# A change to a kernel

A Trainium2 kernel in Tile. Each change is traced through the code before it is run; then its result is given, and at the end why.

## The inputs

From the reference program:

~~~python
kernel_name = 'mk_adj_resnorm_d2_adj_1024_38a92d'
def setup_inputs(seed: int = 0):
    np.random.seed(seed)
    _w = jnp.asarray
    def _rec_inputs():
        import jax
        import jax.numpy as jnp
        _gk = jax.random.key(seed)
        x = -0.0003929 + 0.9999 * jax.random.normal(jax.random.fold_in(_gk, 1), (32, 512, 1024), jnp.float32)
        _w = (1.0 + jnp.arange(512, dtype=jnp.float32)) ** -0.5
        _w = _w / _w.mean()
        _pij = jnp.clip(0.0625 * _w[:, None] * _w[None, :], 0.0, 1.0)
        _a = jax.random.uniform(jax.random.fold_in(_gk, 2), (512, 512)) < _pij
        _a = jnp.logical_or(_a, jnp.swapaxes(_a, -1, -2))
        _a = jnp.logical_or(_a, jnp.eye(512, dtype=bool))
        _af = _a.astype(jnp.float32)
        _af = _af * jax.random.uniform(jax.random.fold_in(_gk, 3), (512, 512), jnp.float32, 0.05, 0.198159)
        adj = _af
        return x, adj
    x, adj = _rec_inputs()
    def _L0_gnn_setup():
        import jax, jax.numpy as jnp
        import numpy as np
        NEG_SLOPE = 0.01
        key = jax.random.key(seed)
        k1, k2, k3, k4, k5 = jax.random.split(key, 5)
        B, C, N, O = (32, 512, 1024, 512)
        x = jax.random.normal(k1, (B, C, N), dtype=jnp.float32)
        wq = jax.random.normal(k2, (C,), dtype=jnp.float32) * (1.0 / np.sqrt(C))
        wk = jax.random.normal(k3, (C,), dtype=jnp.float32) * (1.0 / np.sqrt(C))
        wm = jax.random.normal(k4, (O, C), dtype=jnp.float32) * (1.0 / np.sqrt(C))
        bm = jax.random.normal(k5, (O,), dtype=jnp.float32) * 0.01
        return {'x': x, 'wq': wq, 'wk': wk, 'wm': wm, 'bm': bm}
    _L0_gnn_all = _L0_gnn_setup()
    _L0_gnn_in = {k: v for k, v in _L0_gnn_all.items() if k in ('wq', 'wk', 'bm', )}
    del _L0_gnn_all
    def _L1_gnn_setup():
        import jax, jax.numpy as jnp
        import numpy as np
        DIM = 199
        K_HOP = 3
        def _khop_support(n, k):
            A = np.eye(n, dtype=np.float64)
            idx = np.arange(n)
            A[idx, (idx + 1) % n] = 1.0
            A[(idx + 1) % n, idx] = 1.0
            S = np.linalg.matrix_power(A, k)
            return (S > 0).astype(np.float32)
        key = jax.random.key(seed)
        kx, kk = jax.random.split(key)
        batch, n, f = (256, DIM, 1024)
        x = jax.random.normal(kx, (batch, n, f), dtype=jnp.float32)
        support = jnp.asarray(_khop_support(n, K_HOP))
        limit = float(np.sqrt(6.0 / (n + n)))
        kernel = jax.random.uniform(kk, (n, n), minval=-limit, maxval=limit, dtype=jnp.float32)
        bias = jnp.zeros((f,), dtype=jnp.float32)
        return {'x': x, 'support': support, 'kernel': kernel, 'bias': bias}
    _L1_gnn_all = _L1_gnn_setup()
    _L1_gnn_in = {k: v for k, v in _L1_gnn_all.items() if k in ('bias', )}
    del _L1_gnn_all
    return {
        "x": x,
        "adj": adj,
        "L0_gnn_wq": _L0_gnn_in["wq"],
        "L0_gnn_wk": _L0_gnn_in["wk"],
        "L0_gnn_bm": _L0_gnn_in["bm"],
        "L1_gnn_bias": _L1_gnn_in["bias"],
    }
~~~

## The kernel

This version passes the check below.

~~~python
from contextlib import ExitStack
import concourse.bass as bass
import concourse.tile as tile
from concourse import mybir
from concourse.masks import make_identity
from concourse._compat import with_exitstack
F32 = mybir.dt.float32
BF16 = mybir.dt.bfloat16
I8 = mybir.dt.int8
U32 = mybir.dt.uint32
AF = mybir.ActivationFunctionType
ALU = mybir.AluOpType
AX = mybir.AxisListType
NEG_SLOPE = 0.01
EPS = 1e-5
TINY = 2.0**-126
FAR = -1e30
@with_exitstack
def gat_gcn_resnorm_kernel(
    ctx: ExitStack,
    tc: tile.TileContext,
    x: bass.AP,
    adj: bass.AP,
    wq: bass.AP,
    wk: bass.AP,
    bm: bass.AP,
    bias: bass.AP,
    out: bass.AP,
):
    nc = tc.nc
    P = 128
    B, C, N = x.shape
    CT = C // P
    NT = N // P
    H = 512
    NH = N // H
    CE = C // 2 + 1
    ZW = C + 2
    ZB = ZW + 1
    SC = 32.0
    G = P // 2
    RH = 60
    R = 2 * RH
    NB = N // R + 1
    LAST = N - (NB - 1) * R
    TL = 48
    NS = 2 * ((NB - 1) * RH + TL)
    const = ctx.enter_context(tc.tile_pool(name="const", bufs=1))
    tpool = ctx.enter_context(tc.tile_pool(name="tpool", bufs=1))
    small = ctx.enter_context(tc.tile_pool(name="small", bufs=3))
    single = ctx.enter_context(tc.tile_pool(name="single", bufs=1))
    ps = ctx.enter_context(tc.tile_pool(name="ps", bufs=1, space=bass.MemoryType.PSUM))
    dram = ctx.enter_context(tc.tile_pool(name="dram", bufs=1, space=bass.MemoryType.DRAM))
    ident = const.tile([P, P], F32, name="ident")
    make_identity(nc, ident)
    mhalf = const.tile([P, 1], F32, name="mhalf")
    nc.vector.memset(mhalf, -0.5)
    adj_sb = const.tile([P, CT, C], F32, name="adj_sb")
    nc.sync.dma_start(out=adj_sb, in_=adj.rearrange("(r p) c -> p r c", p=P))
    xall = const.tile([P, 3, CT, N], F32, name="x")
    yall = const.tile([P, CT, N], F32, name="y")
    vall = const.tile([P, CT, N], F32, name="v")
    vec = vall[0 : 3 * CT, CT - 1, 0:P]
    for i, a in enumerate((wq, wk, bm)):
        nc.scalar.dma_start(
            out=vec[i * CT : (i + 1) * CT, :], in_=a.rearrange("(t p) -> t p", p=P)
        )
    nbm = const.tile([P, CT], F32, name="nbm")
    seeds = const.tile([P, 2, H], BF16, name="seeds")
    nc.vector.memset(seeds, 0.0)
    ones = const.tile([P, 1], BF16, name="ones")
    nc.vector.memset(ones, 1.0)
    tri = const.tile([P, 2, G], F32, name="tri")
    nc.vector.memset(tri, 1.0)
    for half in range(2):
        p0 = half * G
        nc.gpsimd.affine_select(
            out=tri[p0 : p0 + G, 0, :], in_=tri[p0 : p0 + G, 0, :], pattern=[[-2, G]],
            compare_op=ALU.is_ge, fill=0.0, base=half * RH, channel_multiplier=1,
        )
        nc.gpsimd.affine_select(
            out=tri[p0 : p0 + G, 1, :], in_=tri[p0 : p0 + G, 1, :], pattern=[[2, G]],
            compare_op=ALU.is_ge, fill=0.0, base=-2 - half * RH, channel_multiplier=-1,
        )
    nc.vector.memset(tri[:, :, 0:1], 1.0)
    for row, i in ((0, 0), (G, 1)):
        nc.vector.memset(tri[row : row + 1, i, :], 1.0)
        nc.vector.memset(tri[row : row + 1, 1 - i, :], 0.0)
    el = const.tile([P, 2], F32, name="el")
    nc.vector.memset(el[:, 0:1], 1.0)
    nc.vector.memset(el[:, 1:2], NEG_SLOPE)
    nc.vector.memset(el[0:1, :], 0.0)
    nc.vector.memset(el[G : G + 1, :], 0.0)
    nel = const.tile([P, 2], F32, name="nel")
    nc.vector.tensor_scalar(nel, el, -1.0, None, ALU.mult)
    first = const.tile([P, 2 * N - P], BF16, name="first")
    nc.vector.memset(first, TINY)
    nc.gpsimd.affine_select(
        out=first, in_=first, pattern=[[-1, 2 * N - P]], compare_op=ALU.is_ge,
        fill=0.0, base=N - P - 1, channel_multiplier=1,
    )
    zrow = const.tile([P, NT, ZW], F32, name="zrow")
    zs = const.tile([P, NB, ZB], F32, name="zs")
    nc.vector.memset(zs, 0.0)
    nc.vector.memset(zs[:, :, 0:1], FAR)
    nc.vector.memset(zs[:, :, C + 1 : ZW], 1.0)
    for row in (0, G):
        nc.vector.memset(zs[row : row + 1, :, C + 1 : ZW], 0.0)
    xs, vs = {}, {}
    for b in range(B):
        xs[b] = xall[:, b % 3]
        vs[b] = vall if b < B - 2 else xall[:, (b - 1) % 3]
    def load(b, ct):
        nc.sync.dma_start(out=xs[b][:, ct, :], in_=x[b, ct * P : (ct + 1) * P, :])
    for b in range(3):
        for ct in range(CT):
            load(b, ct)
        if b == 1:
            nc.sync.dma_start(out=yall[:, 0], in_=bias.partition_broadcast(P))
    tdb = [dram.tile([3 * NS, ZW], F32, name=f"td{i}", tag=f"td{i}") for i in range(2)]
    for td in tdb:
        nc.sync.dma_start(
            out=td.rearrange("(s u) c -> s u c", u=3)[N:NS, 0, :], in_=zs[P + N - NS : P, 0, 0:ZW]
        )
        odd = td.rearrange("(s w u) c -> s w (u c)", w=2, u=3)
        for r in range(0, NS // 2, P):
            n = min(P, NS // 2 - r)
            nc.sync.dma_start(
                out=odd[r : r + n, 0, ZW : 3 * ZW].rearrange("p (j c) -> p j c", j=2)[:, :, 0:1],
                in_=zs[0:n, 0:2, 1:2],
            )
            nc.sync.dma_start(
                out=odd[r : r + n, 1, ZW : 3 * ZW].rearrange("p (j c) -> p j c", j=2),
                in_=zs[0:n, 0:2, 0:ZW],
            )
    wb = const.tile([P, 7, CT // 2, CE], F32, name="wb")
    w1 = adj_sb
    left, right = slice(0, CE), slice(CE, ZW)
    def bank(tag, shape, name):
        return ps.tile(shape, F32, name=name, tag=tag)
    pts = {}
    def turn_vectors(b):
        pt = pts["v"] = bank("T", [P, N], "pt_v")
        nc.tensor.transpose(pt[:, 0 : 3 * CT], vec, ident[0 : 3 * CT, 0 : 3 * CT])
    def keep_vectors(b):
        pt = pts["v"]
        for i in range(2):
            nc.vector.tensor_copy(wb[:, 2 * i + 1, :, 0], pt[:, 2 * i : 2 * i + 2])
            nc.vector.tensor_copy(wb[:, 2 * i, :, CE - 1], pt[:, CT + 2 * i : CT + 2 * i + 2])
        nc.vector.tensor_scalar(nbm, pt[:, 2 * CT : 3 * CT], -1.0, None, ALU.mult)
    def turn_weights(b, ct):
        pt = pts[ct] = bank("ABCT"[ct], [P, C], f"pt_{ct}")
        for ot in range(CT):
            nc.tensor.transpose(
                pt[:, ot * P : (ot + 1) * P], adj_sb[:, ot, ct * P : (ct + 1) * P], ident
            )
    def keep_weights(b, ct, right):
        pt, i = pts[ct], 2 * (ct // 2)
        if right:
            nc.scalar.copy(wb[:, i + 1, ct % 2, 1:CE], pt[:, 0 : C // 2])
        else:
            nc.vector.tensor_copy(wb[:, i, ct % 2, 0 : CE - 1], pt[:, C // 2 : C])
    def differ(b, i):
        to, of, less = ((4, 1, 0), (5, 3, 4), (6, 2, 5), (1, 3, 1))[i]
        nc.vector.tensor_tensor(wb[:, to], wb[:, of], wb[:, less], ALU.subtract)
    def seed_bias(b, i):
        part = yall[:, 1, 0:H].bitcast(BF16)
        b0 = yall[:, 0]
        if i == 0:
            nc.vector.tensor_tensor(b0[:, H:N], b0[:, H:N], b0[:, 0:H], ALU.subtract)
        nc.vector.tensor_copy(part, b0)
        row = 32 * i
        nc.vector.tensor_copy(
            seeds[row : row + 1].rearrange("p h c -> p (h c)"), part[row : row + 1]
        )
        if i < 2:
            nc.vector.tensor_tensor(b0, b0, part, ALU.subtract)
    lo, hi = slice(0, H), slice(H, N)
    C2 = C // 2
    ws = const.tile([P, 3, CT // 2, C2], F32, name="ws")
    a11, a12 = w1[:, 0 : CT // 2, 0:C2], w1[:, CT // 2 : CT, 0:C2]
    a21, a22 = w1[:, 0 : CT // 2, C2:C], w1[:, CT // 2 : CT, C2:C]
    def square_weights(b, i):
        if i == 0:
            nc.vector.scalar_tensor_tensor(w1, adj_sb, SC, adj_sb, ALU.mult, ALU.mult)
        elif i == 1:
            for ct in range(CT):
                w = w1[:, ct, ct * P : (ct + 1) * P]
                nc.vector.scalar_tensor_tensor(w, ident, SC, w, ALU.mult, ALU.add)
        else:
            to, of, more, op = (
                (ws[:, 0], a21, a22, ALU.add), (ws[:, 1], ws[:, 0], a11, ALU.subtract),
                (ws[:, 2], a12, ws[:, 1], ALU.subtract), (a21, a11, a21, ALU.subtract),
            )[i - 2]
            nc.vector.tensor_tensor(to, of, more, op)
    quarters = {
        "A11": a11, "A12": a12, "A22": a22,
        "S1": ws[:, 0], "S2": ws[:, 1], "S3": a21, "S4": ws[:, 2],
    }
    lq = const.tile([P, 2 * NB * G], F32, name="lq")
    lw = lq.rearrange("p (k g) -> p k g", g=G)
    rows = const.tile([P, NT, 3 * ZW], F32, name="rows")
    info = {}
    due = {}
    ops = {}
    zps = {}
    bws = {}
    qbs = {}
    junks = {}
    singles = {}
    tops = {}
    kcs = {}
    mxs = {}
    qmaxs = {}
    qs = {}
    tps = {}
    tss = {}
    owns = {}
    sums0 = {}
    def held(of, key, make):
        if key not in of:
            of[key] = make()
        return of[key]
    def one(name, shape, dtype=F32):
        return lambda b: held(
            singles, (name, b), lambda: single.tile(shape, dtype, name=f"{name}_{b}", tag=name)
        )
    ranked = one("rank", [P, NT])
    index = one("ranki", [P, NT], U32)
    signs = one("sgn", [P, NT])
    weights = one("w", [P, 2, NB])
    mixing = one("ac", [P, NT, 3])
    ratios = one("ra", [P, NT, 3])
    def junk(b):
        return held(
            junks, b,
            lambda: (
                yall[:, 1] if b < 2 else tpool.tile([P, ZW], F32, name=f"junk_{b}", tag="ts0")
            ).bitcast(I8),
        )
    halves = {
        "P1": ("A11", 0, "A"), "P2": ("A12", 2, "C"), "P3": ("S4", 3, "B"), "P4": ("A22", 6, "A"),
        "P5": ("S1", 4, "B"), "P6": ("S2", 5, "A"), "P7": ("S3", 1, "A"),
    }
    order = [
        (g, f"P{p}", i)
        for g, p in (
            (0, 2), (0, 1), (0, 5), (0, 6), (0, 3), (0, 7), (1, 2), (0, 4),
            (1, 5), (1, 1), (1, 3), (1, 6), (1, 7), (1, 4),
        )
        for i in range(2)
    ]
    NP = len(order)
    Q = 2 * P
    def side(b, g, name):
        xb = xs[b]
        if name[0] == "A":
            n, c = (int(i) - 1 for i in name[1:])
            return xb[:, 2 * c : 2 * c + 2, n * H + g * Q : n * H + (g + 1) * Q]
        i = int(name[1]) - 1
        if g == 1 and b > 2:
            return rows[:, i, :].rearrange("p (u c) -> p u c", u=3)[:, 0:3:2, 0:Q]
        of = vall if g == 1 else yall
        return of[:, 2:4, i * Q : (i + 1) * Q]
    def mix(b, g, i, by=nc.vector):
        of, op, more = {
            1: ("A21", ALU.add, "A22"), 2: ("S1", ALU.subtract, "A11"),
            3: ("A11", ALU.subtract, "A21"), 4: ("A12", ALU.subtract, "S2"),
        }[i]
        by.tensor_tensor(side(b, g, f"S{i}"), side(b, g, of), side(b, g, more), op)
    def project(b, i):
        g, name, m = order[i]
        a, w, at = halves[name]
        first = name in ("P1", "P2", "P5")
        zp = held(zps, (b, g, at), lambda: bank(at, [P, 2, H], f"zp_{at}_{b}_{g}"))
        wide = G if f"p{i}" in NARROW.split() else P
        for c in range(2):
            for n in range(0, P, wide):
                nc.tensor.matmul(
                    zp[n : n + wide, m, 0:CE],
                    side(b, g, a)[:, c, m * P + n : m * P + n + wide],
                    wb[:, w, c, :],
                    start=first and c == 0,
                    stop=c == 1,
                    skip_group_check=not first,
                )
    def keep(b, g, what):
        at, half, n, seen = {
            "p1": ("A", right, 0, False), "p5": ("B", left, 4, False),
            "u2": ("A", left, 0, False), "11": ("C", right, 0, True),
            "12": ("B", left, 0, True), "22": ("A", left, 4, True), "21": ("A", right, 4, False),
        }[what]
        to = zrow[:, n + 2 * g : n + 2 * g + 2, half]
        of = zps[b, g, at][:, :, 0:CE]
        if seen:
            nc.vector.tensor_tensor(to, of, to, ALU.add)
        else:
            nc.scalar.copy(to, of)
    def peak(b):
        tops[b] = small.tile([P, 1], F32, name=f"q8_{b}", tag="q8")
        nc.vector.tensor_reduce(tops[b], zrow[:, :, 0], AX.X, ALU.max)
    def ends(b):
        kcs[b] = small.tile([P, NT], F32, name=f"kc_{b}", tag="kc")
        nc.vector.tensor_copy(kcs[b], zrow[:, :, C + 1])
        nc.vector.memset(zrow[:, :, C + 1], 1.0)
    def spread(b):
        qb = qbs[b] = bank("T" if b > 1 else "B", [P, N], f"qb_{b}")
        for nt in range(NT):
            nc.tensor.transpose(
                qb[:, nt * P : (nt + 1) * P], zrow[:, nt, 0:1].to_broadcast([P, P]), ident
            )
    def widen(b):
        mx = mxs[b] = bank("C", [P, N], f"mx_{b}")
        nc.tensor.transpose(mx[:, 0:P], tops.pop(b).to_broadcast([P, P]), ident)
    def highest(b):
        qmax = qmaxs[b] = small.tile([P, 1], F32, name=f"qmax_{b}", tag="qmax")
        bws[b] = small.tile([P, 2], F32, name=f"bw_{b}", tag="bw")
        nc.vector.tensor_reduce(qmax, mxs.pop(b)[:, 0:P], AX.X, ALU.max)
        nc.vector.tensor_scalar(bws[b], nel, qmax, None, ALU.mult)
    def line(b):
        qs[b] = lq[:, 0:N] if b > 1 else vall[:, b]
        nc.scalar.copy(qs[b], qbs[b])
        if b < 2:
            qbs[b] = qs[b]
    def place(b, nt):
        rank, ranki = ranked(b), index(b)
        o = N - P - nt * P
        nc.vector.scalar_tensor_tensor(
            junk(b)[:, 0:N], qbs[b], zrow[:, nt, 0:1], first[:, o : o + N],
            ALU.subtract, ALU.is_lt, accum_out=rank[:, nt : nt + 1],
        )
        if nt % 2:
            nc.vector.tensor_scalar(
                ranki[:, nt - 1 : nt + 1], rank[:, nt - 1 : nt + 1], 3.0, None, ALU.mult
            )
    def send(b, nt):
        td, ranki = tdb[b % 2], index(b)
        sc = nc.gpsimd.indirect_dma_start(
            out=td[:, :],
            out_offset=bass.IndirectOffsetOnAxis(ap=ranki[:, nt : nt + 1], axis=0),
            in_=zrow[:, nt, :],
            in_offset=None,
            bounds_check=3 * N - 3,
            oob_is_err=False,
        )
        tc.declare_no_dep(sc.ins, group=f"sc_{b}", reason="ranks are distinct")
        tc.add_to_no_dep_group(f"sc_{b}", sc.ins)
    def count(b, nt):
        nc.scalar.activation(
            junk(b)[:, N : 2 * N], qs[b], AF.Sign, bias=kcs[b][:, nt : nt + 1],
            accum_out=signs(b)[:, nt : nt + 1],
        )
    def share(b):
        kc, qmax = kcs[b], qmaxs.pop(b)
        half = single.tile([P, NT], U32, name=f"half_{b}", tag="half")
        nc.vector.tensor_scalar(half, signs(b), -0.25, 0.25 * N - 0.25, ALU.mult, ALU.add)
        idx = single.tile([P, NT], U32, name=f"idx_{b}", tag="idx")
        nc.vector.tensor_scalar(idx, half, 2.0, None, ALU.mult)
        t = single.tile([P, 2, NT], F32, name=f"tk_{b}", tag="tk")
        nc.vector.tensor_scalar(t[:, 0, :], kc, qmax, 0.0, ALU.add, ALU.min)
        nc.vector.tensor_scalar(t[:, 1, :], kc, qmax, 0.0, ALU.add, ALU.max)
        tl = single.tile([P, NT], F32, name=f"tl_{b}", tag="tl")
        nc.vector.scalar_tensor_tensor(tl, t[:, 0, :], NEG_SLOPE, t[:, 1, :], ALU.mult, ALU.add)
        info[b] = idx, t, tl
    def share_exp(b):
        idx, t, tl = info[b]
        ac = mixing(b)
        nc.scalar.activation(ac[:, :, 1], t[:, 0, :], AF.Exp, scale=1.0 - NEG_SLOPE)
        nc.scalar.activation(ac[:, :, 2], t[:, 1, :], AF.Exp, scale=NEG_SLOPE - 1.0)
    def fetch(b):
        zd = tdb[b % 2].rearrange("(s u) c -> s u c", u=3)
        full = zd[0 : (NB - 1) * R, 0, :].rearrange("(j q p) c -> q p j c", q=2, p=RH)
        for half in range(2):
            r = (NB - 1) * R + half * RH
            n = min(RH, N - r)
            nc.sync.dma_start(
                out=zs[half * G + 1 : half * G + 1 + n, NB - 1, 0:ZW], in_=zd[r : r + n, 0, :]
            )
        for j0, j1 in ((0, 2), (NB - 2, NB - 1), (2, NB - 2)):
            for half in range(2):
                nc.sync.dma_start(
                    out=zs[half * G + 1 : half * G + 1 + RH, j0:j1, 0:ZW],
                    in_=full[half, :, j0:j1, :],
                )
    some_blocks = (((NB - 2, NB), (0, 2)), ((0, NB - 2), (2, NB)))
    def weigh_exp(b, part):
        for i, (j0, j1) in enumerate(some_blocks[part]):
            nc.scalar.activation(
                weights(b)[:, i, j0:j1], zs[:, j0:j1, 0], AF.Exp,
                bias=bws[b][:, i : i + 1], scale=el[:, i : i + 1],
            )
    def weigh_by(b, part, by=nc.vector):
        w = weights(b)
        for i, (j0, j1) in enumerate(some_blocks[part]):
            if part == 1:
                j0, j1 = max(j0, 1), min(j1, NB - 1)
            k = j0 - 1 if i == 0 else NB - 1 + j0
            by.tensor_tensor(
                lw[:, k : k + j1 - j0],
                tri[:, i, :].unsqueeze(1).to_broadcast([P, j1 - j0, G]),
                w[:, i, j0:j1].unsqueeze(2).to_broadcast([P, j1 - j0, G]),
                ALU.mult,
            )
        if part == 1:
            two = w.rearrange("p i j -> p (i j)")[:, 0 : 2 * NB : 2 * NB - 1]
            nc.vector.tensor_tensor(
                lw[:, 2 * NB - 2 :], tri, two.unsqueeze(2).to_broadcast([P, 2, G]), ALU.mult
            )
    def blocks(step):
        return NB - 1 - step, step
    def table(b, step):
        tp = tps[b, step] = bank("T" if step < NB - 1 else "C", [P, 2, H], f"tp_{b}_{step}")
        js = blocks(step)
        ks = (js[0] - 1 if js[0] else 2 * NB - 2, 2 * NB - 1 if js[1] == NB - 1 else NB - 1 + js[1])
        for h in range(2):
            for i, j in enumerate(js):
                nc.tensor.matmul(
                    tp[i * G : (i + 1) * G, h, 0:CE], lw[:, ks[i], :],
                    zs[:, j, 1 + h * CE : 1 + (h + 1) * CE], start=True, stop=True,
                )
    def table_out(b, step):
        if step < NB // 2:
            ts = tpool.tile([P, ZW], F32, name=f"ts_{b}_{step}", tag=f"ts{step % 2}")
        else:
            ts = zs[:, NB - 1 - step if step < NB - 1 else NB // 2 + 1, 1:ZB]
        tss[b, step] = ts
        nc.scalar.copy(ts.rearrange("p (h c) -> p h c", h=2), tps.pop((b, step))[:, :, 0:CE])
    def carry(b, step, i, by):
        ts, row, to = tss[b, step], i * G, blocks(step)[i] - 1 + 2 * i
        copy = by.copy if by is nc.scalar else by.tensor_copy
        copy(zs[row : row + 1, to, 1:ZW], ts[row : row + 1, 0 : ZW - 1])
    def table_store(b, step):
        ts = tss[b, step]
        td = tdb[b % 2].rearrange("(s w u) c -> s w u c", w=2, u=3)
        for i, j in enumerate(blocks(step)):
            n = RH if j < NB - 1 else TL
            nc.sync.dma_start(
                out=td[j * RH : j * RH + n, 0, 1 + i, 1:ZW],
                in_=ts[i * G + 1 : i * G + 1 + n, 0 : ZW - 1],
            )
    def pick(b, mt):
        nc.gpsimd.indirect_dma_start(
            out=rows[:, mt, :],
            out_offset=None,
            in_=tdb[b % 2].rearrange("(s u) c -> s (u c)", u=3),
            in_offset=bass.IndirectOffsetOnAxis(ap=info[b][0][:, mt : mt + 1], axis=0),
            bounds_check=N,
            oob_is_err=False,
        )
    rg = rows.rearrange("p k (u c) -> p k u c", u=3)
    def own(b, h):
        ks = slice(h * NT // 2, (h + 1) * NT // 2)
        t = owns[b, h] = single.tile([P, NT // 2], F32, name=f"s_{b}_{h}", tag="s")
        nc.vector.tensor_tensor(t, rg[:, ks, 0, 0], kcs[b][:, ks], ALU.add)
        nc.vector.scalar_tensor_tensor(t, t, NEG_SLOPE, t, ALU.mult, ALU.max)
        nc.vector.tensor_tensor(t, t, info[b][2][:, ks], ALU.subtract)
    def own_exp(b, h):
        ks = slice(h * NT // 2, (h + 1) * NT // 2)
        nc.scalar.activation(mixing(b)[:, ks, 0], owns.pop((b, h)), AF.Exp)
    def norm(b, h):
        ac, ra, n = mixing(b), ratios(b), NT // 2
        ks = slice(h * n, (h + 1) * n)
        den = single.tile([P, n], F32, name=f"den_{b}_{h}", tag="den")
        nc.vector.tensor_tensor(ra[:, ks], rg[:, ks, :, C + 1], ac[:, ks], ALU.mult)
        nc.vector.tensor_reduce(den, ra[:, ks], AX.X, ALU.add)
        nc.vector.reciprocal(den, den)
        nc.vector.tensor_tensor(
            ra[:, ks], ac[:, ks], den.unsqueeze(2).to_broadcast([P, n, 3]), ALU.mult
        )
    def scale(b, k):
        u = rg[:, k, 1, 1 : C + 1]
        nc.scalar.activation(u, u, AF.Copy, scale=ratios(b)[:, k, 1:2])
    def gain(b, k, i):
        u = rg[:, k, 1, 1 : C + 1]
        nc.vector.scalar_tensor_tensor(
            u, rg[:, k, i, 1 : C + 1], ratios(b)[:, k, i : i + 1], u, ALU.mult, ALU.add
        )
    turns = {0: "CACA", B - 2: "ABCA", B - 1: "TCBA"}
    def turn(b, ot):
        op = tops[b, ot] = bank(turns.get(b, "CCCC")[ot], [P, N], f"op_{b}_{ot}")
        for mt in range(NT):
            nc.tensor.transpose(
                op[:, mt * P : (mt + 1) * P], rg[:, mt, 1, 1 + ot * P : 1 + (ot + 1) * P], ident
            )
    def add(b, ot):
        sm = sums0[b, ot] = small.tile([P, 1], F32, name=f"sm_{b}_{ot}", tag="sm", bufs=2)
        nc.vector.scalar_tensor_tensor(
            yall[:, ot], tops.pop((b, ot)), nbm[:, ot : ot + 1], xs[b][:, ot], ALU.max, ALU.add,
            accum_out=sm,
        )
    def square(b, ot):
        nm, sq = (small.tile([P, 1], F32, name=f"{i}_{b}_{ot}", tag=i) for i in ("nm", "sq"))
        nc.scalar.activation(nm, sums0.pop((b, ot)), AF.Copy, scale=-1.0 / N)
        nc.scalar.activation(xs[b][:, ot], yall[:, ot], AF.Square, bias=nm, accum_out=sq)
        due[0, b, ot] = nm, sq
    def root0(b, ot):
        nm, sq = due[0, b, ot]
        r = small.tile([P, 1], F32, name=f"r_{b}_{ot}", tag="r")
        nc.gpsimd.tensor_scalar(r, sq, N * EPS, None, ALU.add)
        nc.gpsimd.tensor_tensor(r, r, mhalf, ALU.pow)
        due[0, b, ot] = nm, r
    def finish(b, ot):
        nm, r = due.pop((0, b, ot))
        nb = small.tile([P, 1], F32, name=f"nb_{b}_{ot}", tag="nb0", bufs=2)
        nc.scalar.activation(nb, nm, AF.Copy, scale=r)
        nc.scalar.activation(yall[:, ot], yall[:, ot], AF.Identity, bias=nb, scale=r)
    y1, y2 = yall[:, 0 : CT // 2], yall[:, CT // 2 : CT]
    parts = {
        "Y11": y1[:, :, lo], "Y12": y1[:, :, hi], "Y21": y2[:, :, lo], "Y22": y2[:, :, hi],
        "T3": y1[:, :, hi], "T4": y1[:, :, lo],
    }
    def part(b, name):
        if name in parts:
            return parts[name]
        i = int(name[1]) - 1
        if b < B - 2:
            u = rows[:, 5 + i, :].rearrange("p (u c) -> p u c", u=3)
            return u[:, 0:3:2, 0:H]
        return vall[:, i, :].rearrange("p (a f) -> p a f", f=H)
    def less(b, i):
        name = f"T{i}"
        of, by = {
            "T1": ("Y12", "Y11"), "T2": ("Y22", "T1"), "T3": ("Y22", "Y12"), "T4": ("Y21", "T2"),
        }[name]
        nc.vector.tensor_tensor(part(b, name), part(b, of), part(b, by), ALU.subtract)
    def seed(b, at):
        o = ops[b, at] = bank(at, [P, 2, H], f"o{at}_{b}")
        for m in range(2):
            nc.tensor.matmul(
                o[:, m, :], ones.to_broadcast([P, P]), seeds[:, "AB".index(at), :],
                start=True, stop=True,
            )
    products = (
        ("A11", "Y11", "A"), ("S1", "T1", "B"), ("S2", "T2", "A"), ("A12", "Y21", "C"),
        ("S3", "T3", "A"), ("S4", "Y22", "B"), ("A22", "T4", "A"),
    )
    NM = 2 * len(products)
    def multiply(b, i):
        (w, y, at), m = products[i // 2], i % 2
        fresh = at == "C"
        o = held(ops, (b, at), lambda: bank(at, [P, 2, H], f"o{at}_{b}"))
        for a in range(CT // 2):
            nc.tensor.matmul(
                o[:, m, :], quarters[w][:, a, m * P : (m + 1) * P],
                part(b, y)[:, a, :], start=fresh and a == 0, stop=a == CT // 2 - 1,
                skip_group_check=not fresh,
            )
    upper, lower = slice(0, CT // 2), slice(CT // 2, CT)
    names = ("p1", "p5", "u2", "11", "22", "12", "21")
    def read(b, what, m=None):
        at, of, half, seen = {
            "p1": ("A", upper, lo, False), "p5": ("B", lower, hi, False),
            "u2": ("A", upper, hi, False), "12": ("B", upper, hi, True),
            "22": ("A", lower, hi, True), "11": ("C", upper, lo, True),
            "21": ("A", lower, lo, False),
        }[what]
        to, o = vs[b][:, of, half], ops[b, at]
        if m is not None:
            to, o = to[:, m, :], o[:, m, :]
        if seen:
            nc.vector.tensor_tensor(to, o, to, ALU.add)
        else:
            nc.scalar.copy(to, o)
    def stats(b, mt):
        st = small.tile([P, NH, 6], F32, name=f"st_{b}_{mt}", tag="st")
        for h in range(NH):
            nc.vector.bn_stats(st[:, h, :], vs[b][:, mt, h * H : (h + 1) * H])
        mv = due[1, b, mt] = small.tile([P, 2], F32, name=f"mv_{b}_{mt}", tag="mv", bufs=4)
        nc.vector.bn_aggr(mv, st)
    def root(b, mt):
        mv = due[1, b, mt]
        rs = small.tile([P, 1], F32, name=f"rs_{b}_{mt}", tag="rs", bufs=4)
        nc.gpsimd.tensor_scalar(rs, mv[:, 1:2], EPS, None, ALU.add)
        nc.gpsimd.tensor_tensor(rs, rs, mhalf, ALU.pow)
        due[1, b, mt] = mv, rs
    def shift(b, mt):
        mv, rs = due[1, b, mt]
        nb = small.tile([P, 1], F32, name=f"nb1_{b}_{mt}", tag="nb")
        nc.vector.scalar_tensor_tensor(nb, mv[:, 0:1], -1.0, rs, ALU.mult, ALU.mult)
        due[1, b, mt] = rs, nb
    def apply(b, mt, by=None):
        t = vs[b][:, mt]
        rs, nb = due.pop((1, b, mt))
        if by is None:
            nc.scalar.activation(t, t, AF.Identity, bias=nb, scale=rs)
        else:
            by.tensor_scalar(t, t, rs, nb, ALU.mult, ALU.add)
    def store(b, mt):
        nc.sync.dma_start(out=out[b, mt * P : (mt + 1) * P, :], in_=vs[b][:, mt])
    parted = {}
    def half(b, mt, h):
        st = held(
            parted, mt, lambda: small.tile([P, NH, 6], F32, name=f"st_{b}_{mt}", tag="st")
        )
        nc.vector.bn_stats(st[:, h, :], vs[b][:, mt, h * H : (h + 1) * H])
    def both(b, mt):
        mv = due[1, b, mt] = small.tile([P, 2], F32, name=f"mv_{b}_{mt}", tag="mv", bufs=4)
        nc.vector.bn_aggr(mv, parted[mt])
    def apply_half(b, mt, h):
        t = vs[b][:, mt, h * H : (h + 1) * H]
        rs, nb = due[1, b, mt]
        if h == 0:
            nc.scalar.activation(t, t, AF.Identity, bias=nb, scale=rs)
        else:
            nc.vector.tensor_scalar(t, t, rs, nb, ALU.mult, ALU.add)
    def store_half(b, mt, h):
        f = slice(h * H, (h + 1) * H)
        nc.sync.dma_start(out=out[b, mt * P : (mt + 1) * P, f], in_=vs[b][:, mt, f])
    steps = {}
    def also(role, name, f, *at):
        steps[name] = role, f, at
    for i in range(NP):
        also(2, f"p{i}", project, i)
    for g in range(2):
        for what in names:
            also(2, f"k{g}{what}", keep, g, what)
        for i in range(1, 5):
            also(3 - g, f"x{g}{i}", mix, g, i)
    for name, f in (
        ("pk", peak), ("qb", spread), ("mx", widen), ("mr", highest), ("ql", line), ("en", ends),
        ("fe", fetch),
    ):
        also(2, name, f)
    for nt in range(NT):
        also(2, f"r{nt}", place, nt)
        also(2, f"c{nt}", count, nt)
        also(2, f"sd{nt}", send, nt)
        also(1, f"pi{nt}", pick, nt)
        also(nt < NT // 2, f"sc{nt}", scale, nt)
        also(0, f"ga{nt}", gain, nt, 2)
        also(0, f"gb{nt}", gain, nt, 0)
    also(1, "sh", share)
    also(1, "sx", share_exp)
    for h in range(2):
        also(1, f"wx{h}", weigh_exp, h)
        also(1, f"wb{h}", weigh_by, h)
        also(1 - h, f"oa{h}", own, h)
        also(1 - h, f"ox{h}", own_exp, h)
        also(1 - h, f"no{h}", norm, h)
    for k in range(NB):
        also(1, f"t{k}", table, k)
        also(1, f"e{k}", table_out, k)
        if k < NB - 1:
            also(1, f"cp{k}", carry, k, 0, nc.gpsimd)
            also(1, f"ca{k}", carry, k, 1, nc.scalar)
        also(1, f"ts{k}", table_store, k)
    for ot in range(CT):
        also(0, f"u{ot}", turn, ot)
        also(0, f"ad{ot}", add, ot)
        also(0, f"sq{ot}", square, ot)
        also(0, f"rt{ot}", root0, ot)
        also(0, f"y{ot}", finish, ot)
        also(3, f"ld{ot}", load, ot)
        also(0, f"T{ot + 1}", less, ot + 1)
        also(-1, f"st{ot}", stats, ot)
        also(-1, f"ro{ot}", root, ot)
        also(-1, f"sf{ot}", shift, ot)
        also(-1, f"av{ot}", apply, ot)
        also(-1, f"so{ot}", store, ot)
    also(0, "sA", seed, "A")
    also(0, "sB", seed, "B")
    for i in range(NM):
        also(0, f"m{i}", multiply, i)
    for what in names:
        also(0, f"rd{what}", read, what)
        for m in range(2):
            also(0, f"rh{what}{m}", read, what, m)
    for mt in range(CT):
        also(0, f"ag{mt}", both, mt)
        for h in range(2):
            also(0, f"hb{mt}{h}", half, mt, h)
            also(0, f"fa{mt}{h}", apply_half, mt, h)
            also(0, f"fo{mt}{h}", store_half, mt, h)
    also(0, "wv", turn_vectors)
    also(0, "wk", keep_vectors)
    for i in range(3):
        also(0, f"sb{i}", seed_bias, i)
    for i in range(CT):
        also(0, f"wt{i}", turn_weights, i)
        also(0, f"wl{i}", keep_weights, i, 0)
        also(0, f"wr{i}", keep_weights, i, 1)
        also(0, f"wd{i}", differ, i)
    for i in range(6):
        also(0, f"qw{i}", square_weights, i)
    done = set()
    def do(b, names, **how):
        for name in names.split():
            role, f, at = steps[name]
            if 0 <= b < B and (name, b) not in done:
                done.add((name, b))
                f(b, *at, **how)
    def run(s, plan):
        for name in plan.split():
            do(s + steps[name][0], name)
    BEGIN = """
    @0 wv wt1 wt0 wt2 wr2 wr1 wr0 wk x01 wt3 wl0 wl2 x02 wr3 wl1 p2 wd0 wd1 p3 x11 p4 x12 k0p1 wl3
    p0 x13 wd2 p6 x14 p7 wd3 x03 p5 k0u2 x04 p11 k0p5 @1 x01 @0 qw0 p10 p8 p1 @1 x03 @0 p9 k022 p15
    k012 p14 p17 k021 p16 p18 k1p5 @1 x11 @0 p19 @1 x02 @0 qw1 p20 k1p1 p22 p23 p21 k1u2 @1 x12 @0
    qw2 p25 @1 x04 @0 p24 k112 k011 k122 qb p26 ql p27 r0 p13 k121 r1 p12 k111 r2 en pk sd1 r3 mx @1
    p2 @0 sd0 r4 @1 p5 @0 sd3 r5 @1 p3 @0 mr sd4 r6 @1 p4 p0 @0 sd5 r7 @1 k0p1 p1 @0 sd2 @1 p7 k011
    p6 @0 sd6 @1 x14 @2 x01 @1 p12 k0u2 @0 sd7 sb0 @1 p13 p10 k0p5 p8 p9 x13 p11 k012 @2 x02 @1 p16
    @0 fe @1 k022 p17 @0 sb1 @1 p14 k1p5 p15 @0 sb2 @1 p21 k021 p19 @0 c0 @1 p18 p20 k1p1 @0 c1 @1
    k111 p22 p23 @0 wx0 wb0 t0 @2 x11 @1 k1u2 @2 x12 @1 p25 @2 x03 @0 e0 @1 p24 k112 @0 ca0 ts0 cp0
    c2 t1 @1 k122 @0 wx1 @1 qb @0 wb1 e1 @1 p27 @0 ts1 @1 ql @0 cp1 @1 pk @0 c3 @1 p26 r0 @2 p4 @1
    k121 r1 @0 c4 @1 en @0 ca1 t2 @1 r4 @0 c5 @1 sd1 r5 @2 p5 @0 e2 ca2 @1 mx @0 ts2 cp2 @1 mr @0 c6
    @1 sd4 @0 t3 @1 r2 @2 p2 @1 sd0 r3 @0 e3 ca3 ts3 cp3 @1 r6 @0 t4 @2 p1 @1 sd5 r7 @0 e4 ca4 cp4
    @1 sd3 @0 t5 @2 p3 @1 sd7 @0 e5 ts5 @2 k0p1 @0 cp5 ca5 @1 sd2 @0 t6 @2 p0 @0 e6 @2 k0p5 @0 cp6
    ts6 @2 k011 @0 ca6 @1 sd6 @0 t7 @2 x13 x14 p6 @0 e7 @2 p7 @0 ca7 cp7 ts7 t8 ts4 @2 k0u2 p11 @0
    e8 c7 @2 p10 @0 ts8 @1 fe @0 sh @2 k022 x04 p14 @0 qw3 pi0 @2 p15 p9 @1 wx0 wb0 @2 k021 @1 c0 @2
    p18 @1 t0 c1 @2 p19 @1 c2 @2 p8 @1 e0 ca0 cp0 ts0 @2 k012 @1 c3 @0 pi2 @2 k1p1 @0 pi1 @2 p22 @0
    pi3 @2 p23 @0 pi7 @2 p17 @0 pi5 @2 k1u2 p16 @1 c4 @0 pi6 @1 t1 @2 k1p5 @1 wx1 @0 pi4 @2 p24 @1
    wb1 c5 @2 p20 p12 p25 p21 p13 @0 oa0 ox0 sx no0 @2 k122 @0 sc0 @2 k112 @1 e1 @2 p27 @0 ga0 sc2
    @1 ts1 ca1 cp1 @0 sc1 gb0 @1 t2 @0 ga1 gb1 @1 e2 @0 sc3 @2 k111 @1 cp2 ca2 @0 ga2 @1 t3 @0 ga3
    gb3 @2 p26 @0 oa1 @1 e3 @0 ox1 @1 cp3 @0 no1 gb2 sc4 sc5 ga4 sc6 ga5 @1 ca3 @0 ga6 sc7 @1 t4 @0
    gb5 @1 c6 @0 ga7 gb4 gb7 @1 e4 @0 gb6 u0 @1 ca4 ts4 @2 k121 @1 cp4 ts3 c7 @0 ad0 @1 t5 ts2 @0 u1
    @1 sh e5 @0 sq0 u2 @1 cp5 @0 ad1 @1 ca5 t6 @0 rt0 @3 ld0 @2 en @0 ad2 sq1 @2 pk @0 u3 @1 e6 @3
    ld1 @2 mx @1 ca6 cp6 @0 sB @2 mr @0 sq2 rt1 ad3 @1 t7 @0 qw5 @3 ld2 @1 e7 @0 sA @1 ts6 @0 rt2 y0
    @2 qb @1 ts5 cp7 ca7 @2 r0 @1 ts7 t8 @0 sq3 @2 r1 @1 e8 @0 rt3 y1 m1 @1 ts8 @2 r2 sd1 @3 ld3 @2
    ql r3 sd0 @0 y2 m0 @2 r4 sd2 @0 y3 m7 qw4 @2 c0 @1 pi3 @0 T1 m6 @2 c1 r5 @1 pi2 @0 rdp1 m2 @1
    pi1 @0 T2 @2 c2 r6 @1 pi0 @0 m5 @2 c3 @0 T3 m4 T4 @3 x01 @0 m3 @2 r7 @0 rdu2 rd11 m9 @2 sd7 @0
    rdp5 @1 sx @2 c4 sd5 @0 m8 @1 pi5 @0 m11 rd22 @2 sd4 @0 m10 @1 pi6 oa0 ox0 @2 c5 @1 no0 @2 sd3
    @0 m13 @3 x02 @1 sc2 @3 x03 @1 sc1 @2 sd6 @0 rd12 @1 sc0 @0 m12 @3 x04 @1 pi7 @0 rd21 @1 pi4 @2
    c6 c7 @1 sc3 @2 fe
    """
    END = """
    @28 st1 @31 p0 @29 ga2 @31 p4 @29 ga0 @31 p2 @28 st3 @31 p1 @29 ga3 @31 p3 @28 ro3 @29 gb0 @31
    p5 x11 k0p1 @29 gb2 @31 p6 k0p5 @28 st0 @31 p7 p8 @28 sf3 @29 ga1 @31 k0u2 @28 ro0 @31 x13 p10
    k011 p11 @28 sf0 @29 gb1 @28 av0 @31 p9 @29 oa1 @31 k022 @29 ox1 @28 av3 @31 p13 @29 no1 @31 p14
    @28 st2 @29 sc6 @30 wx0 @31 p15 @29 sc7 @30 wb0 @28 ro2 @30 t0 @31 k021 @29 sc4 @28 ro1 sf2 @31
    x12 p18 @29 ga6 @30 e0 @31 p19 @30 ca0 @31 k012 @30 ts0 cp0 @29 gb3 @30 t1 @31 k1p1 @29 ga7 sc5
    @31 p16 @29 gb7 @30 e1 @31 p12 @28 sf1 @30 wx1 cp1 ts1 ca1 @31 p17 @30 wb1 @28 so3 av1 @30 t2
    @29 ga4 ga5 @31 p23 @30 e2 sh @31 p22 k1p5 @30 cp2 @31 k111 @30 ca2 t3 @29 gb4 @31 k1u2 @29 gb6
    @31 p25 @30 e3 @29 gb5 @30 ca3 @29 u0 @30 cp3 @28 av2 @30 t4 @29 ad0 @28 so2 @31 p24 @30 e4 @31
    x14 @30 ca4 @29 u1 @30 ts4 cp4 @31 k122 @29 sq0 @30 ts2 t5 @29 ad1 @28 so0 @31 p20 @30 e5 ca5
    @29 u2 @30 cp5 @29 sq1 @30 t6 @29 ad2 @31 p21 @30 e6 ca6 @29 u3 @30 cp6 ts6 @31 k112 @29 sq2 @30
    ts3 @31 pk @30 t7 @29 ad3 @28 so1 @31 p27 @30 ts5 e7 ca7 @31 mx @30 cp7 ts7 @31 qb mr @29 rt0
    @30 t8 @31 ql r0 @29 rt1 @31 p26 @30 e8 @31 r1 @29 sB @30 ts8 @31 k121 @29 y0 @31 en @29 sA @31
    r2 sd1 @29 sq3 @31 r3 sd0 @29 y1 m0 @30 pi3 @31 r4 c0 @30 pi2 @31 r5 @29 m1 @30 pi0 @29 T1 rt3
    @31 r6 @29 m2 rt2 @31 r7 sd2 @29 y2 m3 @31 sd3 @30 sx @29 rdp5 @30 pi1 @29 y3 m11 @31 sd5 @29
    rdp1 T2 @31 c1 sd7 @29 m5 @31 c2 sd6 @29 m7 @31 c3 sd4 @29 m10 @30 pi7 pi5 @29 m6 @30 oa0 ox0
    no0 @29 m4 T3 @30 sc3 sc0 @29 rd11 @31 fe @29 rdu2 T4 @31 c4 @29 m9 @30 sc2 @31 c5 @29 m8 @31 c6
    @29 rd22 @30 sc1 @31 c7 @29 rd12 m13 st0 @31 wx0 wb0 t0 @30 ga3 ga0 ga1 @31 e0 ca0 @29 st1 @31
    ts0 cp0 @30 pi6 @31 t1 @30 gb1 @29 m12 @31 e1 @30 gb3 @31 ca1 ts1 cp1 wx1 @29 ro0 @31 wb1 @29
    rd21 @31 t2 @30 pi4 ga2 @29 sf0 st2 @31 e2 ca2 cp2 t3 e3 ca3 cp3 @29 av0 ro1 @31 t4 @29 sf1 @30
    gb0 @31 e4 cp4 @30 oa1 ox1 @31 ca4 t5 @30 no1 gb2 sc4 sc5 ga4 sc7 ga5 @31 e5 @30 ga7 sc6 @31 cp5
    ca5 @30 ga6 @31 t6 @29 av1 @30 gb4 gb6 @29 so1 @30 gb5 @31 e6 @30 gb7 u1 @31 ca6 ts6 @29 st3 @31
    cp6 @29 ro2 @31 ts4 t7 ts2 @30 u0 @31 e7 ts3 ca7 @30 u3 @31 cp7 ts7 t8 @30 ad0 @31 ts5 e8 @30
    ad1 sq0 @31 ts8 @30 u2 @29 sf2 @31 sh @29 so0 @30 sq1 rt0 ad2 @31 sx @30 ad3 sq2 @31 pi0 @30 sA
    y0 rt1 @31 pi1 @30 y1 m1 @31 pi3 @30 sq3 T1 @31 pi2 @30 m0 rt2 sB rdp1 rt3 m3 y2 @31 pi7 @30 y3
    m7 @31 pi5 @30 T2 m6 @31 pi4 @30 T4 @31 pi6 @30 T3 m4 @29 ro3 @31 oa0 @30 m5 @31 ox0 no0 @30
    rd11 @31 sc2 @30 m2 rdu2 @31 ga2 sc3 @30 m9 @31 gb2 sc1 sc0 ga1 @30 rdp5 m8 @31 ga3 ga0 @29 av2
    @31 gb3 @30 m11 rd22 @31 gb0 @30 m13 @31 oa1 ox1 no1 @30 m12 @31 gb1 sc4 sc7 ga4 @30 m10 @31 sc5
    ga7 @30 rd21 @31 gb4 gb7 sc6 ga5 ga6 gb5 gb6 u0 @30 rd12 @31 u1 ad0 u2 sq0 ad1 u3 ad2 sq1 rt0
    ad3 sB y0 rt1 @30 st0 @31 sA y1 m0 @29 sf3 @31 sq2 @30 ro0 @31 T1 m1 sq3 rt2 m3 y2 rt3 y3 m2
    rdp1 T2 m6 rdp5 @30 st1 @29 av3 @31 m5 @30 sf0 st2 ro1 @31 m4 T4 @30 ro2 @31 T3 m7 rdu2 @30 sf1
    @31 rh110 @30 av1 st3 @31 m8 @30 so1 sf2 @29 so2 @30 ro3 av2 @29 so3 @31 m9 rh220 @30 av0 @31
    rh111 hb21 m10 rh221 @30 sf3 @31 hb31 @30 av3 @31 m11 rh120 @30 so3 @31 st0 @30 so0 so2 @31 m12
    rh121 ro0 st1 m13 rh210 sf0 hb20 ro1 av0 sf1 ag2 rh211 so0 ro2 av1 hb30 ag3 sf2 ro3 fa21 so1
    fa20 fo20 sf3 fa31 fa30 fo21 fo31 fo30
    """
    SLOT = """
    st1 p4 st0 p2 ga2 p5 ro0 st3 p3 p0 k0p1 ga0 k0p5 ro3 p1 st2 ro1 p7 ga3 p6 ro2 gb2 p8 sf3 k0u2
    sf0 ga1 av3 p10 gb0 k011 p11 x13 p12 oa1 k022 p9 ox1 av0 no1 p14 gb3 sc7 k012 p15 wx0 wb0 t0 x11
    k021 ga7 sc4 p19 sf1 gb1 e0 p17 ca0 ts0 sf2 cp0 sc6 x12 t1 av1 ga6 p16 gb6 e1 p18 wx1 cp1 ts1
    ca1 wb1 p13 so1 k1p1 sc5 t2 ga4 gb7 p22 e2 x14 p23 ca2 k111 cp2 ga5 t3 k1u2 k1p5 gb5 p24 gb4 e3
    ca3 u0 ts3 cp3 av2 so3 t4 ad0 so2 p21 so0 e4 ts2 ca4 u1 cp4 sq0 t5 ad1 p20 ld0 e5 ca5 u2 cp5 ts5
    sq1 rt0 t6 ad2 p25 ld1 rt1 e6 y0 u3 ts6 k122 cp6 k112 p26 ca6 pk ad3 sq2 t7 p27 e7 ld2 mx cp7
    ts7 k121 qb mr ca7 rt2 en ts4 y1 t8 r0 sA e8 r1 sB sq3 ts8 m0 sh sd0 ql ld3 T1 m1 c0 sd1 r2 m3
    rdp1 pi3 r3 y2 m2 rt3 r4 pi2 y3 m6 pi0 c1 T2 m7 sx pi1 T4 rdp5 c2 T3 m4 c3 pi5 r5 m5 r6 sd5 m11
    x01 rdu2 sd4 x02 c4 r7 m8 pi4 rd11 sd3 m9 sd7 oa0 m10 rd22 ox0 sd6 no0 m12 sd2 x04 sc2 x03 c5
    rd12 m13 pi7 sc0 pi6 sc3 rd21 c6 sc1 c7 fe
    """
    NARROW = "p1 p6 p7 p8 p9 p10 p11 p12 p13 p14 p16 p17 p18 p19 p20 p22 p23 p24 p25 p27"
    def listed(plan):
        b = 0
        for name in plan.split():
            if name[0] == "@":
                b = int(name[1:])
            else:
                do(b, name)
    with tc.manual_schedule():
        listed(BEGIN)
        for s in range(1, B - 3):
            run(s, SLOT)
        listed(END)
_INS = ["x", "adj", "L0_gnn_wq", "L0_gnn_wk", "L0_gnn_bm", "L1_gnn_bias"]
_OUTS = [((32, 512, 1024), "float32")]
def kernel(**inputs):
    import numpy as _np
    import concourse.bacc as _bacc
    import concourse.tile as _tile
    from concourse import mybir as _mybir
    from concourse.bass_utils import run_bass_kernel_spmd as _run
    nc = _bacc.Bacc("TRN2", target_bir_lowering=False, num_devices=1)
    arrays, args = {}, []
    for name in _INS:
        a = _np.ascontiguousarray(inputs[name])
        arrays[f"in_{name}_dram"] = a
        args.append(nc.dram_tensor(f"in_{name}_dram", a.shape, _mybir.dt.from_np(a.dtype), kind="ExternalInput").ap())
    for i, (shape, dtype) in enumerate(_OUTS):
        dt = _mybir.dt.from_np(_np.dtype(dtype))
        args.append(nc.dram_tensor(f"out_{i}_dram", shape, dt, kind="ExternalOutput").ap())
    with _tile.TileContext(nc) as tc:
        gat_gcn_resnorm_kernel(tc, *args)
    r = _run(nc, [arrays], core_ids=[0])
    got = tuple(r.results[0][f"out_{i}_dram"] for i in range(len(_OUTS)))
    return got[0]
~~~

## The check

Each version is built for the chip and then run in the instruction-level simulator with its race detector on. The run must end, and the outputs must be finite and agree with the reference within bounds. A version can fail by a data race, a semaphore race, a deadlock, NaN or inf, wrong values, a read of memory that it has not written, or a refusal by the build. The simulator fills memory that was never written with NaN and refuses most reads of bytes that still belong to an earlier tile. Tile gives a tile its slot at its first write; tiles of one tag take their slots in the order in which the code first writes them, while other ready work may be reordered; a deadlock over slots is found when the kernel is built.

## Change 1, to the kernel above

~~~diff
--- before.py
+++ after.py
@@ -66,7 +66,7 @@
             out=vec[i * CT : (i + 1) * CT, :], in_=a.rearrange("(t p) -> t p", p=P)
         )
     nbm = const.tile([P, CT], F32, name="nbm")
-    seeds = const.tile([P, 2, H], BF16, name="seeds")
+    seeds = const.tile([P, H], BF16, name="seeds")
     nc.vector.memset(seeds, 0.0)
     ones = const.tile([P, 1], BF16, name="ones")
     nc.vector.memset(ones, 1.0)
@@ -169,10 +169,11 @@
         if i == 0:
             nc.vector.tensor_tensor(b0[:, H:N], b0[:, H:N], b0[:, 0:H], ALU.subtract)
         nc.vector.tensor_copy(part, b0)
-        row = 32 * i
-        nc.vector.tensor_copy(
-            seeds[row : row + 1].rearrange("p h c -> p (h c)"), part[row : row + 1]
-        )
+        for g in range(4):
+            h = g // 2
+            nc.sync.dma_start(
+                out=seeds[32 * g + i : 32 * g + i + 1, :], in_=part[i : i + 1, h * H : (h + 1) * H]
+            )
         if i < 2:
             nc.vector.tensor_tensor(b0, b0, part, ALU.subtract)
     lo, hi = slice(0, H), slice(H, N)
@@ -526,9 +527,10 @@
     def seed(b, at):
         o = ops[b, at] = bank(at, [P, 2, H], f"o{at}_{b}")
         for m in range(2):
+            g = 2 * "AB".index(at) + m
+            of = slice(32 * g, 32 * g + 3)
             nc.tensor.matmul(
-                o[:, m, :], ones.to_broadcast([P, P]), seeds[:, "AB".index(at), :],
-                start=True, stop=True,
+                o[:, m, :], ones[of].to_broadcast([3, P]), seeds[of], start=True, stop=True
             )
     products = (
         ("A11", "Y11", "A"), ("S1", "T1", "B"), ("S2", "T2", "A"), ("A12", "Y21", "C"),
~~~

### Trace

1. The hunks in order.
 - Tile `seeds` goes from `[P, 2, H]` to `[P, H]` BF16, so 2048 bytes per partition become 1024. Pool `const` shrinks.
 - `seed_bias` replaces one VectorE row copy with four `nc.sync.dma_start` calls per `i`, from `part[i : i + 1, h*H : (h+1)*H]` to row `32*g + i` of `seeds`. It touches `yall[:, 1]` (through `part`), `seeds` and the SP queue.
 - `seed` takes a three-partition slice `of` of both `ones` and `seeds` for each `m`, with `g = 2 * "AB".index(at) + m`. Its outputs are unchanged: `o[:, m, :]` of tags A and B, two banks each.

2. Index map. For `i=0`, g=0..3 writes rows 0, 32, 64, 96. For `i=1` the rows are 1, 33, 65, 97. For `i=2` they are 2, 34, 66, 98. With `h = g // 2`, g=0 and 1 hold columns 0..511, and g=2 and 3 hold columns 512..1023. In `seed`, at "A" m=0,1 gives g=0,1, which is the low half. At "B" g=2,3 gives the high half. The old code read `seeds[:, 0, :]` for A and `seeds[:, 1, :]` for B, the same halves.

3. Values. Does the three-way split survive the changed source partition? The bias arrives by `bias.partition_broadcast(P)` into `yall[:, 0]`, so every partition holds the same row. The subtract for `i == 0`, the cast into `part` and `b0 - part` all act on all 128 partitions. Partition `i` therefore holds the same bits as partition `32*i` did. The matmul adds rows `32g`, `32g+1`, `32g+2`, which are the leading bf16 part, its residue and the second residue. That is the sum formerly taken over rows 0, 32 and 64 with zeros elsewhere. The weights are 1.0 either way, and the sum is finite and equal up to rounding.

4. Shapes. `part` is `yall[:, 1, 0:H].bitcast(BF16)`: 512 fp32 become 1024 bf16. A source slice is `[1, 512]` bf16 and the destination `seeds[r : r+1, :]` is `[1, 512]` bf16. There is no cast, so the SP queue may carry it; of what the Trainium skill's DMA page reserves for GpSimd, casts and accumulation among it, this plain copy has nothing. Both sides are SBUF, with one contiguous run of 1024 bytes. A one-partition DMA starting at row 1 or 97 steps no partition in a later dimension. Legal.

5. Is anything unwritten read? Each matmul reads rows `32g..32g+2`, all 512 columns. The memset covers all of `seeds` and twelve DMAs cover exactly those twelve rows. In BEGIN, `sb0`, `sb1`, `sb2` at @0 precede the first `sB` and `sA`. `ones` is memset on all P rows. Closed.

6. Ordering of memset, DMA and matmul. The VectorE memset of `seeds` precedes the DMA writes: a write-after-write across processors. The matmul reads follow the DMA writes. All are ordinary accesses to a pool tile, with no `declare_no_dep` on them (the only such group is `sc_{b}`), so Tile places the waits. The twelve DMAs write distinct rows and need no mutual order.

7. Reuse of `part`. Can `sb1`'s `tensor_copy(part, b0)` overwrite bytes that `sb0`'s DMA still reads? Formerly both were on VectorE; now the reader is a DMA. The access is through a bitcast view of `yall`, in the same tile and byte range 0..2047 of `yall[:, 1]`. The tracked write-after-read makes the VectorE copy wait for four DMA completions. The residue subtraction only reads `part` and writes `b0`, which the DMAs do not touch.

8. Later writers of those bytes: `junk(b)` for b < 2 is `yall[:, 1]` as I8. `place` writes bytes 0..1023 and `count` writes 1024..2047. For b=0 all of r0..r7 come before `sb0`. `c0` at @0 comes after `sb2` and is on ScalarE, so it needs a wait on the last DMAs; `r0` at @1 likewise on VectorE. The same tracked tile supplies both. Earlier writers are ordered the same way before the `sb0` copy. `mix` at g=0 uses `yall[:, 2:4]`, which is disjoint.

9. Deadlock question: SP now waits on VectorE and VectorE on SP. Order on SP: the `sb0` DMAs, then `fe` for batch 0, then the `sb1` DMAs, then the `sb2` DMAs. The VectorE copy in `sb1` waits for the `sb0` DMAs, which stand before `fe`. The `sb2` copy waits for the `sb1` DMAs, which stand behind `fe`. `fe` waits for scatters sd0..sd7, all listed before `sb0`, whose ranks come from earlier VectorE work. Every wait points backwards in the listed order, and no new pool slot is requested. No cycle forms.

10. Matmul operands. `ones[of].to_broadcast([3, P])` is `[3, 128]` and `seeds[of]` is `[3, 512]`; K=3 on both, output `[128, 512]` fp32, one bank. Both operands start at partition 32g: 0, 32, 64, 96. Is 96 legal? The Trainium skill's TensorE page allows operand starts at 0/32/64/96 and measures four K=32 row tiles. Three rows from 96 end at 98, inside that row group. `ones[of]` and `seeds[of]` take one index, the form the removed line used with `seeds[row : row + 1]`. A builder check narrower than that rule is not among the printed lines; that residue remains.

11. Row tiles and PSUM. The PSUM page warns that two TensorE writes from different row tiles into one bank and quadrant collide. Within `seed("A")`, g=0 writes bank 0 of the tile and g=1 writes bank 1. Within `seed("B")`, g=2 and g=3 again take separate banks. A and B are separate tags, so the four small matmuls hit four different banks, even when overlapped.

12. Then the accumulating writes: SLOT has `sA e8 r1 sB ... T1 m1`, and END has `sA y1 m0`. `multiply` has K=128 and adds into the bank that the seed wrote. Is that a different row tile in flight together? The K=128 matmul occupies all four row groups, including that of the seed, so it is no disjoint tile beside it. The measured collision concerns row tiles of one tiling mode. The page also says MATMULs start and complete in program order, so the seed's write lands first. The exact treatment of a mode switch is not stated, which leaves slight doubt.

13. Accumulation bits. `start=True` on the seed clears bits over its 2 KiB bank and four quadrants, then sets all 512 columns. M is still 128 and the columns still 512, so the following `start=False` products add as before. The prior tenants of tags A and B are released on their readers, as before.

14. Weighing. No certain fault was found. The riskiest new accesses are the SP reads of `part` against the next overwrite, closed by the tracked tile `yall` under `nc.vector.tensor_copy(part, b0)`, and the K=3 matmul at partition 96, closed by the start rule 0/32/64/96. If something fails, a builder refusal of base 96 would be met first, ahead of a row-tile complaint. The forecast is that the version passes.

Verdict before the run: it passes the check (chance of passing: 77 in 100).

### Result

The version passed the check. It also gave the right result on a Trainium2 chip.

## Why change 1 passed

A near version read memory that it had not written, or went out of bounds:

~~~text
RuntimeError: Attempt to read data for psum tensor oA_30_17967 (id: 764) accessed memory that's potentially conflicting with
  - op_30_3_17883 (line 140, id: 761)
~~~

From that version to this one:

~~~diff
--- before.py
+++ after.py
@@ -526,13 +526,10 @@
         nc.vector.tensor_tensor(part(b, name), part(b, of), part(b, by), ALU.subtract)
     def seed(b, at):
-        if at == "A":
-            return
-        for at in "AB":
-            ops[b, at] = bank(at, [P, 2, H], f"o{at}_{b}")
-        for g in range(4):
-            o = ops[b, "AB"[g // 2]]
+        o = ops[b, at] = bank(at, [P, 2, H], f"o{at}_{b}")
+        for m in range(2):
+            g = 2 * "AB".index(at) + m
             of = slice(32 * g, 32 * g + 3)
             nc.tensor.matmul(
-                o[:, g % 2, :], ones[of].to_broadcast([3, P]), seeds[of], start=True, stop=True
+                o[:, m, :], ones[of].to_broadcast([3, P]), seeds[of], start=True, stop=True
             )
     products = (
~~~

The fragile place is batch 30 in `END`: `@30 sA y0 rt1 ... y1 m1 ... T1 ... m0 rt2 sB rdp1`. Both halves of product 0, `m1` and `m0`, accumulate into tag A before `sB` is reached. Since `at == "A"`, `fresh` is false and both matmuls run without `start`. They are right only if `sA` has already written the tile. Here `o = ops[b, at] = bank(at, [P, 2, H], f"o{at}_{b}")` followed by two `start=True` matmuls does that at `sA`, for A alone.

The near version returned at `"A"` and seeded both tags at `"B"`. At batch 30 `m1` then found no `ops[30, "A"]`, so `held` made `oA_30` and its first matmul added to bytes last owned by `op_30_3`, the fourth turn of `"ABCA"`, also tag A. The message names exactly that pair. `sB` would later have replaced the tile and dropped product 0. `SLOT`, batches 0, 29 and 31 have both seeds before their first product, so only batch 30 exposes it.

The PSUM page gives the rule: a matmul without `first_mm` adds where the bit is set, so a group on bits that earlier matmuls left set, over data that was not zeroed, must begin with a matmul that has `first_mm`. The near version on a chip: not run.

The trace in hindsight. The forecast was right. Steps 10, 11 and 13 carried it: legal row bases, separate banks, and a full-bank `start=True` seed. Step 12 quoted `sA e8 r1 sB ... T1 m1` and `sA y1 m0`, but not batch 30, the one list where tag A products precede `sB`; the seed-before-product order was thus sampled rather than closed. The chip's right result settles the doubt about base 96 and, for this kernel, the doubt in step 12 about K=3 seeds followed by K=128 products. Step 10's doubt about an unprinted builder check is settled by the build.

To carry over. When a seeding matmul for an accumulation group is moved or merged with another tag's, check in every hand-written schedule list, for each batch, that the seed precedes the group's first `start=False` matmul; a `held` lookup can otherwise create the tile unseeded.
